# A change to a kernel

A Trainium2 kernel in Tile for eight cores. Each change is traced through the code before it is run; then its result is given, and at the end why.

## The inputs

From the reference program:

~~~python
kernel_name = 'mk_adaln_ffn_d1_seqx_r8_b13512'
~~~

The reference program's inputs, by name, type and shape, before any split over the cores:

~~~text
x: bfloat16 [32, 32, 256]
cond_2048: bfloat16 [32, 256]
L0_cond_coupling: bfloat16 [256, 256]
L0_cond_bias: bfloat16 [256]
L0_ffn_router_w: bfloat16 [256, 32]
L0_ffn_w_gate: bfloat16 [32, 256, 96]
L0_ffn_w_up: bfloat16 [32, 256, 96]
L0_ffn_w_down: bfloat16 [32, 96, 256]
L0_ffn_ws_gate: bfloat16 [256, 512]
L0_ffn_ws_up: bfloat16 [256, 512]
L0_ffn_ws_down: bfloat16 [512, 256]
~~~

## The kernel

This version passes the check below. Lines that stand in the diff are not repeated here, as marked.

~~~python
import concourse.bass as bass
import concourse.tile as tile
from concourse import mybir
from concourse.dve_ops import TENSOR_ADD_SAT
F32 = mybir.dt.float32
BF16 = mybir.dt.bfloat16
ALU = mybir.AluOpType
ACT = mybir.ActivationFunctionType
T, NB, H, NJ = 32, 4, 256, 2
DT, EPS, ALPHA, BETA, CLAMP = 0.01, 0.08, 0.7, 0.8, 20.0
# ... lines 11 to 17 stand in the diff
    c = DT * EPS / 2.0
    b = BETA
    p2 = dict(pi=1 - c * b, Q=c / 600, R2=0.0, R3=0.0, R4=0.0)
    p3 = {k: (1.0 if k == "pi" else 0.0) + (c / 200 if k == "R2" else 0.0) - c * b * p2[k] for k in p2}
    p4 = {k: (1.0 if k == "pi" else 0.0) + (2 * c / 200 if k == "R3" else 0.0) - 2 * c * b * p3[k] for k in p2}
    w = {k: (p2[k] + 2 * p3[k] + (1 - c * b) * p4[k] - (1.0 if k == "pi" else 0.0)) / 3 for k in p2}
    w["R4"] += c / 300
    sd2 = dict(pi=-1.0, Q=1 / 3, R2=0.0, R3=0.0, R4=0.0)
    sd3 = {k: -p2[k] for k in p2}
    sd3["Q"] += 1 / 3
    sd4 = {k: -p3[k] for k in p2}
    sd4["Q"] += 1 / 6
    sda = {k: -p4[k] + 2 * sd4[k] for k in p2}
    sda["Q"] -= 1 / 3
    sda["R2"] += 1.0
    sda["R3"] += 2.0
    ps = w["R4"]
    w = {k: (v if k == "pi" else v / ps) for k, v in w.items()}
    for r in (sd2, sd3, sd4, sda):
        r["pi"] *= ps
    return dict(sd2=sd2, sd3=sd3, sd4=sd4, sda=sda, w=w), ps
class Feeder:
    def __init__(self):
        self.q = {"pe": [], "act": [], "dve": [], "pool": [], "sp": []}
        self.now = 0
    def add(self, eng, cost, fn, deps=()):
        item = dict(eng=eng, cost=cost, fn=fn, deps=list(deps), at=None)
        self.q[eng].append(item)
        return item
    def ready(self, item, lag):
        return all(d["at"] is not None and self.now - d["at"] >= lag * (2 if d["eng"] == "pe" else 1) for d in item["deps"])
    def feed(self, eng, budget):
        q = self.q[eng]
        while q and q[0]["cost"] <= budget and self.ready(q[0], 1):
            item = q.pop(0)
            item["fn"]()
            item["at"] = self.now
            budget -= item["cost"]
        self.q["sp"] and self.drain_one("sp")
    def drain_one(self, eng):
        q = self.q[eng]
        if q and self.ready(q[0], 0):
            item = q.pop(0)
            item["fn"]()
            item["at"] = self.now
            return True
        return False
    def drain(self):
        while any(self.q.values()):
            moved = False
            for eng in ("pe", "act", "dve", "pool", "sp"):
                moved = self.drain_one(eng) or moved
            assert moved, {k: len(v) for k, v in self.q.items()}
def kernel(tc, ins, outs):
    nc = tc.nc
    out = outs[0]
    x, cond = ins["x"], ins["cond_2048"]
    coup, bias = ins["L0_cond_coupling"], ins["L0_cond_bias"]
    eng = mybir.EngineType
    LC, PS = linear_coefs()
    PLO, PHI = (-CLAMP - ALPHA / BETA) / PS, (CLAMP - ALPHA / BETA) / PS
    with (
        tc.sbuf_pool(name="const", bufs=1) as cp,
        tc.sbuf_pool(name="work", bufs=3) as wp,
        tc.sbuf_pool(name="ffn", bufs=2) as fp,
        tc.tile_pool(name="dram", bufs=2, space=bass.MemoryType.DRAM) as dp,
    ):
        xt = cp.tile([128, H], BF16, name="xt")
        cb = cp.tile([5, H], BF16, name="cb")
        cr = cp.tile([128, NJ, H], BF16, name="cr")
        nc.sync.dma_start(out=cb[0:4, :], in_=cond[:, :])
# ... lines 89 to 94 stand in the diff
        wd = cp.tile([128, NK, H], BF16, name="wd")
        sg_w = cp.tile([128, NJ, NS], BF16, name="sg_w")
        su_w = cp.tile([128, NJ, NS], BF16, name="su_w")
        sd_w = cp.tile([128, 4, H], BF16, name="sd_w")
        nc.sync.dma_start(out=rwb[:], in_=ins["L0_ffn_router_w"][:, :].rearrange("(j p) e -> p j e", p=128))
        for e0 in (0, 16):
            for w, src in ((wg, "L0_ffn_w_gate"), (wu, "L0_ffn_w_up")):
                for j in range(NJ):
                    nc.sync.dma_start(out=w[:, j, e0 * NI:(e0 + 16) * NI].rearrange("p (e i) -> p e i", i=NI),
                                      in_=ins[src][e0:e0 + 16, j * 128:(j + 1) * 128, :].rearrange("e p i -> p e i"))
            k0 = e0 * NI // 128
            nc.sync.dma_start(out=wd[:, k0:k0 + NK // 2, :],
                              in_=ins["L0_ffn_w_down"][:, :, :].rearrange("e i h -> (e i) h").rearrange("(k p) h -> p k h", p=128)[:, k0:k0 + NK // 2, :])
        nc.sync.dma_start(out=sg_w[:], in_=ins["L0_ffn_ws_gate"][:, :].rearrange("(j p) s -> p j s", p=128))
        nc.sync.dma_start(out=su_w[:], in_=ins["L0_ffn_ws_up"][:, :].rearrange("(j p) s -> p j s", p=128))
        nc.sync.dma_start(out=sd_w[:], in_=ins["L0_ffn_ws_down"][:, :].rearrange("(k p) h -> p k h", p=128))
        ident = cp.tile([128, 128], BF16, name="ident")
        nc.gpsimd.memset(ident[:], 0.0)
        nc.gpsimd.affine_select(out=ident[:], in_=ident[:], compare_op=ALU.not_equal, fill=1.0,
                                base=0, pattern=[[-1, 128]], channel_multiplier=1)
        ident2 = cp.tile([128, 128], BF16, name="ident2")
        nc.gpsimd.tensor_scalar(ident2[:], ident[:], 2.0, None, op0=ALU.mult)
        KT = {}
        for key, cols in (("pi", ("sd3", "sd4", "sda", "w")), ("Q", ("sd4", "sda", "w")), ("R2", ("sda", "w"))):
            kt = cp.tile([128, len(cols), 8], F32, name=f"K{key}")
# ... lines 120 to 139 stand in the diff
        with tc.psum_pool(name="pre", bufs=1) as pp:
            for j in range(NJ):
# ... lines 142 to 148 stand in the diff
                for jm in range(NJ):
                    nc.tensor.transpose(pT[:, jm * 128:(jm + 1) * 128], cr[:, jm, jk * 128:(jk + 1) * 128], ident[:])
                nc.vector.tensor_copy(CT[:, jk, :], pT[:])
                nc.vector.tensor_scalar_mul(CT2[:, jk, :], CT[:, jk, :], 2.0)
            for j in range(NJ):
# ... lines 154 to 163 stand in the diff
            nc.vector.memset(zer[:], 0.0)
            for i in range(2):
# ... lines 166 to 310 stand in the diff
                    nc.scalar.copy(yT[:, :, tok], st["O"][:])
                fd.add("act", 150, evac, [p])
            def A(i):
# ... lines 314 to 319 stand in the diff
                                     rhs=Tt[:, jk * 4:jk * 4 + 4], start=False, stop=True, skip_group_check=True)
            def mmF(i, b, Ft, W):
                nc.tensor.matmul(R[i][b][:, 0:8], lhsT=W[:], rhs=Ft[:], start=False, stop=True, skip_group_check=True)
            def passes(i, Tt, Ft):
                mmT(i, 1, Tt, CT)
                mmT(i, 0, Tt, CT)
                mmF(i, 0, Ft, ident)
            def stt(o, in0, sc, in1):
                nc.vector.scalar_tensor_tensor(o, in0=in0, scalar=sc, op0=ALU.mult, in1=in1, op1=ALU.add)
            def tanh(src, U):
                Tt = wp.tile([128, 8], BF16, name="Tt")
                nc.scalar.activation(Tt[:], src, ACT.Tanh, scale=1.0 / U)
                fd.feed("act", 500)
                return Tt
            def fsq(src, U):
                s = wp.tile([128, 8], F32, name="s")
                nc.vector.scalar_tensor_tensor(s[:], in0=src, scalar=-1.0 / (3.0 * U ** 3), op0=ALU.mult, in1=src, op1=ALU.mult)
                return s
            def ffin(s, src, U, extra=0.0, dt=BF16, name="Ft"):
                Ft = wp.tile([128, 8], dt, name=name)
                nc.vector.scalar_tensor_tensor(Ft[:], in0=s[:], scalar=1.0 / U + extra, op0=ALU.add, in1=src, op1=ALU.mult)
                return Ft
            def w8(name):
                return wp.tile([128, 8], F32, name=name)
            def lin(name, key, cols, src, base):
                m = wp.tile([128, cols, 8], F32, name=f"m{key}")
                nc.gpsimd.tensor_tensor(m[:], KT[key][:], src.unsqueeze(1).broadcast_to((128, cols, 8)), op=ALU.mult)
                o = wp.tile([128, cols, 8], F32, name=name)
                nc.gpsimd.tensor_tensor(o[:], m[:], base, op=ALU.add)
                return o
            def l0(t, pi):
                m = wp.tile([128, 4, 8], F32, name="L0")
                nc.gpsimd.tensor_tensor(m[:], KT["pi"][:], pi.unsqueeze(1).broadcast_to((128, 4, 8)), op=ALU.mult)
                nc.gpsimd.tensor_tensor(m[:, 0:3, :], m[:, 0:3, :], ehat[:, t].rearrange("p c j b -> p c (j b)"), op=ALU.add)
                return m
            def e1(t):
                return ehat[:, t, 0].rearrange("p j b -> p (j b)")
            def advance(o, bank, F):
# ... lines 358 to 364 stand in the diff
            stt(D(1), pi0[:], LC["sd2"]["pi"], e1(0))
            L0 = l0(0, pi0[:])
# ... lines 367 to 378 stand in the diff
                for b in (1, 0):
                    stt(R[0][b][:, 0:8], Q, LC["sd3"]["Q"], L0[:, 0, :])
                L1 = lin("L1", "Q", 3, Q, L0[:, 1:4, :])
                fd.feed("pool", 130)
                passes(1, T1, F1)
                fd.feed("pe", 13)
                fd.now += 1
                T2 = tanh(A(1), 200.0)
                R2 = w8("R2")
                advance(R2[:], 1, X1[:])
                gap()
                s = fsq(R2[:], 200.0)
                gap()
                F2 = ffin(s, R2[:], 200.0)
                for b in (1, 0):
                    stt(R[1][b][:, 0:8], R2[:], LC["sd4"]["R2"], L1[:, 0, :])
                L2 = lin("L2", "R2", 2, R2[:], L1[:, 1:3, :])
                fd.feed("pool", 130)
                passes(0, T2, F2)
                fd.feed("pe", 13)
                fd.now += 1
                T3 = tanh(A(0), 200.0)
                R3 = w8("R3")
                advance(R3[:], 0, F2[:])
                gap()
                s = fsq(R3[:], 200.0)
                gap()
                F3 = ffin(s, R3[:], 200.0)
                for b in (1, 0):
                    stt(R[0][b][:, 0:8], R3[:], LC["sda"]["R3"], L2[:, 0, :])
                w3 = w8("w3")
                stt(w3[:], R3[:], LC["w"]["R3"], L2[:, 1, :])
                passes(1, T3, F3)
                for b in (1, 0):
                    mmT(0, b, T3, CT2)
                    mmF(0, b, F3, ident2)
                fd.feed("pool", 130)
                fd.feed("pe", 4)
                fd.now += 1
                T4 = tanh(A(1), 100.0)
                R4 = w8("R4")
                advance(R4[:], 1, F3[:])
                gap()
                s = fsq(R4[:], 100.0)
                if t < T - 1:
                    pn = w8("pn")
                    nc.vector.custom_op(TENSOR_ADD_SAT, out=pn[:], in0=R4[:], in1=w3[:], s0=PHI, s1=PLO)
                F4 = ffin(s, R4[:], 100.0)
                if t < T - 1:
                    g1 = w8("g1")
                    stt(g1[:], pn[:], LC["sd2"]["pi"], e1(t + 1))
                    stt(D(1), pn[:], LC["sd2"]["pi"], e1(t + 1))
                    L0 = l0(t + 1, pn[:])
                fd.feed("pool", 130)
                passes(0, T4, F4)
# ... lines 434 to 454 stand in the diff
~~~

## The check

Each version is built for the chip and then run in the instruction-level simulator with its race detector on. The run must end, and the outputs must be finite and agree with the reference within bounds. A version can fail by a data race, a semaphore race, a deadlock, NaN or inf, wrong values, a read of memory that it has not written, or a refusal by the build. The simulator fills memory that was never written with NaN and refuses most reads of bytes that still belong to an earlier tile. Tile gives a tile its slot at its first write; tiles of one tag take their slots in the order in which the code first writes them, while other ready work may be reordered; a deadlock over slots is found when the kernel is built. The race detector takes semaphore waits and drains, with what follows from them, as order. Queue order serves between TensorE's matmuls and transposes, except in the row-tile case below; on another engine it does not order a compute instruction's write after an earlier compute instruction's read, whatever the distance. It also counts as data races, when nothing orders them, two engines on one PSUM bank and 32-partition quadrant, reads included; two matmuls from different row tiles of one tiling mode into one bank and quadrant; and two Pool instructions in which different Q7 cores both read or both write the same 16 partitions, the cores being counted from each operand's start partition. A wait on an engine's compute instruction covers its earlier compute instructions. Most reads of SBUF or PSUM bytes last written under another tensor's name are refused, padding included.

## Change 1, to the kernel above

~~~diff
--- before.py
+++ after.py
@@ -11,7 +11,7 @@
 SHARD = ("core_a", "core_b", "hbm")
 NE, NI, NS = 32, 96, 512
 NK = NE * NI // 128
-CH = 8
+BOUNDS = (0, 8, 16, 24, 32)
 def input_shard_spec():
     return {"x": (SHARD, None, None), "cond_2048": (SHARD, None)}
 def linear_coefs():
@@ -89,6 +89,8 @@
         nc.scalar.dma_start(out=cr[:], in_=coup[:, :].rearrange("(j m) k -> m j k", m=128))
         nc.sync.dma_start(out=cb[4:5, :], in_=bias[None, :])
         nc.sync.dma_start(out=xt[:], in_=x[:, :, :].rearrange("b t h -> t b h"))
+        xtl = cp.tile([(T - BOUNDS[-2]) * NB, H], BF16, name="xtl")
+        nc.scalar.dma_start(out=xtl[:], in_=x[:, BOUNDS[-2]:T, :].rearrange("b t h -> t b h"))
         rwb = cp.tile([128, NJ, NE], BF16, name="rwb")
         wg = cp.tile([128, NJ, NE * NI], BF16, name="wg")
         wu = cp.tile([128, NJ, NE * NI], BF16, name="wu")
@@ -120,20 +122,33 @@
             for i, col in enumerate(cols):
                 nc.gpsimd.memset(kt[:, i, :], LC[col][key])
             KT[key] = kt
-        sel = cp.tile([128, NK, 128], BF16, name="sel")
-        cwT = [cp.tile([128, CH * NB], BF16, name=f"cwT{i}") for i in range(2)]
-        for i in range(2):
-            nc.gpsimd.memset(cwT[i][:], 0.0)
-        rw = cp.tile([128, NJ, 128], F32, name="rw")
-        nc.gpsimd.memset(rw[:], 0.0)
+        emask = cp.tile([128, 8], BF16, name="emask")
+        base = cp.tile([128, 3 * 128], BF16, name="base")
+        nc.gpsimd.memset(emask[:], 1.0)
+        nc.gpsimd.memset(base[:], 1.0)
+        for mul, b0 in ((1, 0), (-1, 1)):
+            nc.gpsimd.affine_select(out=emask[:], in_=emask[:], compare_op=ALU.is_ge, fill=0.0, base=3 * b0,
+                                    pattern=[[-4 * mul, 8]], channel_multiplier=mul)
+            nc.gpsimd.affine_select(out=base[:], in_=base[:], compare_op=ALU.is_ge, fill=0.0, base=(NI - 1) * b0,
+                                    pattern=[[mul, 384]], channel_multiplier=-NI * mul)
+        rep4 = cp.tile([128, 32, 4], BF16, name="rep4")
+        nc.vector.tensor_copy(rep4[:], ident[:, 0:4].unsqueeze(1).broadcast_to((128, 32, 4)))
+        sel = cp.tile([128, 3, 128], BF16, name="sel")
+        cws = [(cp.tile([32, NE], BF16, name=f"cwz{i}"), cp.tile([128, 8, 32], BF16, name=f"cwm{i}")) for i in range(2)]
+        for z, m in cws:
+            nc.vector.memset(z[:], 0.0)
+            nc.vector.memset(m[:], 0.0)
+        rw = cp.tile([128, NJ, NE], F32, name="rw")
         CT = cp.tile([128, NJ, H], BF16, name="CT")
         CT2 = cp.tile([128, NJ, H], BF16, name="CT2")
         ehat = cp.tile([128, T, 3, NJ, NB], F32, name="ehat")
-        qtr = cp.tile([128, T + 1, 8], F32, name="qtr")
+        qtr = cp.tile([128, NJ, T + 33, NB], F32, name="qtr")
+        nc.gpsimd.memset(qtr[:, :, 1:, :], 0.0)
         qb = cp.tile([128, NJ, T, NB], BF16, name="qb")
         yT = cp.tile([128, NJ, T * NB], BF16, name="yT")
         bcol = cp.tile([128, NJ], F32, name="bcol")
         pi0 = cp.tile([128, 8], F32, name="pi0")
+        q0 = cp.tile([128, 8], F32, name="q0")
         warm = cp.tile([128, 1], F32, name="warm")
         nc.vector.memset(warm[:], 0.0)
         nc.scalar.activation(warm[:], warm[:], ACT.Silu)
@@ -142,7 +157,7 @@
                 pc = pp.tile([128, 6], BF16, name=f"pc{j}")
                 nc.tensor.transpose(pc[:, 0:5], cb[0:5, j * 128:(j + 1) * 128], ident[0:5, 0:5])
                 nc.vector.tensor_scalar(pi0[:, j * 4:j * 4 + 4], pc[:, 0:4], 1.0 / PS, -ALPHA / BETA / PS, op0=ALU.mult, op1=ALU.add)
-                nc.vector.tensor_scalar_mul(qtr[:, 0, j * 4:j * 4 + 4], pc[:, 0:4], 600.0)
+                nc.vector.tensor_scalar_mul(q0[:, j * 4:j * 4 + 4], pc[:, 0:4], 600.0)
                 nc.vector.tensor_scalar_add(bcol[:, j:j + 1], pc[:, 4:5], -ALPHA / BETA)
             for jk in range(NJ):
                 pT = pp.tile([128, H], BF16, name=f"pT{jk}")
@@ -154,10 +169,12 @@
                 px = pp.tile([128, 128], BF16, name=f"px{j}")
                 nc.tensor.transpose(px[:], xt[:, j * 128:(j + 1) * 128], ident[:])
                 nc.vector.tensor_scalar_add(ehat[:, :, 0, j, :], px[:].rearrange("p (t b) -> p t b", b=NB), bcol[:, j:j + 1])
-            for t0, t1 in ((0, 4), (4, T)):
-                nc.gpsimd.tensor_copy(ehat[:, t0:t1, 1], ehat[:, t0:t1, 0])
-                nc.gpsimd.tensor_scalar(ehat[:, t0:t1, 2], ehat[:, t0:t1, 0], 3.0, None, op0=ALU.mult)
-            nc.gpsimd.tensor_copy(rw[:, :, 0:NE], rwb[:])
+            nc.gpsimd.tensor_copy(ehat[:, 0:2, 1], ehat[:, 0:2, 0])
+            nc.gpsimd.tensor_scalar(ehat[:, 0:2, 2], ehat[:, 0:2, 0], 3.0, None, op0=ALU.mult)
+            nc.gpsimd.tensor_copy(rw[:], rwb[:])
+            pse = pp.tile([128, 384], F32, name="pse")
+            nc.tensor.matmul(pse[:], lhsT=rep4[:].rearrange("p g a -> p (g a)"), rhs=base[:], start=True, stop=True)
+            nc.scalar.copy(sel[:].rearrange("p m r -> p (m r)"), pse[:])
         with tc.psum_pool(name="scan", bufs=1) as sp, tc.manual_schedule(engines={eng.PE, eng.Activation, eng.DVE, eng.Pool}):
             R = [[sp.tile([128, 512], F32, name=f"R{i}{b}") for b in range(2)] for i in range(2)]
             zer = cp.tile([128, 8], BF16, name="zer")
@@ -166,145 +183,167 @@
                 for b in range(2):
                     nc.tensor.matmul(R[i][b][:, 0:8], lhsT=ident[:], rhs=zer[:], start=True, stop=True)
             fd = Feeder()
-            def build_sel(k0):
+            def ehat_part(ta, tb, c):
                 def f():
-                    v = sel[:, k0:k0 + 3, :]
-                    nc.gpsimd.memset(v, 1.0)
-                    for base, mul in ((128 * k0, 1), (NI - 1 - 128 * k0, -1)):
-                        nc.gpsimd.affine_select(out=v, in_=v, compare_op=ALU.is_ge, fill=0.0, base=base,
-                                                pattern=[[128 * mul, 3], [mul, 128]], channel_multiplier=-NI * mul)
+                    nc.scalar.activation(ehat[:, ta:tb, c], ehat[:, ta:tb, 0], ACT.Copy, scale=3.0 if c == 2 else 1.0)
                 return f
-            for k0 in range(0, NK, 3):
-                fd.add("pool", 130, build_sel(k0))
-            def chunk(c, tail):
-                NT = CH * NB
-                tok = slice(c * NT, (c + 1) * NT)
+            for ta, tb in ((2, 7), (7, 12), (12, 17), (17, 22), (22, 27), (27, T)):
+                for c in (1, 2):
+                    fd.add("act", 240, ehat_part(ta, tb, c))
+            def route(NT, rows, lgp, cwz, cwm, tl):
+                st = {}
+                def mk(name, shape, dt=F32):
+                    st[name] = tl(shape, dt, name)
+                    return st[name]
+                def r_max():
+                    nc.vector.max(mk("m8", [32, 8])[rows, :], lgp()[rows, 0:NE])
+                def r_nm():
+                    nc.vector.tensor_scalar_mul(mk("nm", [32, 1])[rows, :], st["m8"][rows, 0:1], -0.5 / 600.0)
+                def r_th():
+                    nc.scalar.activation(mk("th", [32, NE])[rows, :], lgp()[rows, 0:NE], ACT.Tanh, bias=st["nm"][rows, :], scale=0.5 / 600.0)
+                def r_dn():
+                    nc.vector.tensor_scalar(mk("dn", [32, NE])[rows, :], st["th"][rows, :], -1.0, 1.0, op0=ALU.mult, op1=ALU.add)
+                def r_rc():
+                    nc.vector.reciprocal(mk("rc", [32, NE])[rows, :], st["dn"][rows, :])
+                def r_ex():
+                    nc.vector.scalar_tensor_tensor(mk("ex", [32, NE])[rows, :], in0=st["th"][rows, :], scalar=1.0, op0=ALU.add, in1=st["rc"][rows, :], op1=ALU.mult)
+                def r_em():
+                    nc.vector.scalar_tensor_tensor(mk("em", [32, NE])[rows, :], in0=lgp()[rows, 0:NE], scalar=st["m8"][rows, 3:4], op0=ALU.is_ge,
+                                                   in1=st["ex"][rows, :], op1=ALU.mult)
+                def r_ss():
+                    nc.vector.reduce_sum(mk("ss", [32, 1])[rows, :], st["em"][rows, :], axis=mybir.AxisListType.X)
+                def r_rs():
+                    nc.vector.reciprocal(mk("rs", [32, 1])[rows, :], st["ss"][rows, :])
+                def r_cw():
+                    nc.vector.tensor_scalar(cwz[rows, :], st["em"][rows, :], st["rs"][rows, :], None, op0=ALU.mult)
+                def r_tr():
+                    nc.vector.transpose(mk("cwT", [32, 32], BF16)[:], cwz[:])
+                def r_cm():
+                    nc.vector.tensor_tensor(cwm[0:32, :, 0:NT], st["cwT"][:, 0:NT].unsqueeze(1).broadcast_to((32, 8, NT)),
+                                            emask[0:32, :].unsqueeze(2).broadcast_to((32, 8, NT)), op=ALU.mult)
+                return [("dve", r_max), ("dve", r_nm), ("act", r_th), ("dve", r_dn), ("dve", r_rc), ("dve", r_ex), ("dve", r_em),
+                        ("dve", r_ss), ("dve", r_rs), ("dve", r_cw), ("dve", r_tr), ("dve", r_cm)]
+            def mm_logits(dst, t0):
+                for j in range(NJ):
+                    nc.tensor.matmul(dst, lhsT=qtr[:, j, t0 + 1:t0 + 33, :].rearrange("p t b -> p (t b)"), rhs=rw[:, j, :], start=(j == 0), stop=(j == NJ - 1))
+            def mm_bcast(dst, cwm, m, NT):
+                nc.tensor.matmul(dst, lhsT=sel[:, m, :], rhs=cwm[:, :, 0:NT], start=True, stop=True)
+            def mm_gu(G, U, kind, i, cols, qbc):
+                for dst, we, ws in ((G, wg, sg_w), (U, wu, su_w)):
+                    for j in range(NJ):
+                        w = (we if kind == "e" else ws)[:, j, i * 128:(i + 1) * 128]
+                        nc.tensor.matmul(dst[:, cols], lhsT=w, rhs=qbc[j], start=(j == 0), stop=(j == NJ - 1))
+            TILES = [("s", k) for k in range(4)] + [("e", 3 * g + m) for m in range(3) for g in range(8)]
+            def chunk(c):
+                t0, t1 = BOUNDS[c], BOUNDS[c + 1]
+                NT = (t1 - t0) * NB
+                tok = slice(t0 * NB, t1 * NB)
+                rows = slice(0, NT)
                 qbc = [qb[:, j, :, :].rearrange("p t b -> p (t b)")[:, tok] for j in range(NJ)]
+                cwz, cwm = cws[c % 2]
                 st = {}
                 def conv(j):
                     def f():
-                        e = nc.vector if tail else nc.gpsimd
-                        e.tensor_scalar(qb[:, j, c * CH:(c + 1) * CH, :], qtr[:, c * CH + 1:(c + 1) * CH + 1, j * 4:j * 4 + 4],
-                                        1.0 / 600.0, None, op0=ALU.mult)
-                    return f
-                i_conv = [fd.add("dve" if tail else "pool", 1, conv(j)) for j in range(NJ)]
+                        nc.scalar.activation(qb[:, j, t0:t1, :], qtr[:, j, t0 + 1:t1 + 1, :], ACT.Copy, scale=1.0 / 600.0)
+                    return f
+                i_conv = [fd.add("act", 190, conv(j)) for j in range(NJ)]
                 def logits():
-                    st["lgT"] = sp.tile([128, NT], F32, name="lgT")
-                    for j in range(NJ):
-                        nc.tensor.matmul(st["lgT"][:], lhsT=rw[:, j, :], rhs=qtr[:, c * CH + 1:(c + 1) * CH + 1, j * 4:j * 4 + 4],
-                                         start=(j == 0), stop=(j == NJ - 1))
-                def tl(name, shape, dt=F32):
-                    st[name] = fp.tile(shape, dt, name=name)
-                    return st[name]
-                def r1():
-                    nc.vector.tensor_scalar_mul(tl("lt", [32, NT])[:], st["lgT"][0:32, :], 1.0 / 600.0)
-                def r2():
-                    nc.vector.transpose(tl("lg", [32, NE])[:], st["lt"][:])
-                def r3():
-                    nc.vector.max(tl("m8", [32, 8])[:], st["lg"][:])
-                def r4():
-                    nc.vector.tensor_scalar_mul(tl("nm", [32, 1])[:], st["m8"][:, 0:1], -0.5)
-                def r5():
-                    nc.scalar.activation(tl("th", [32, NE])[:], st["lg"][:], ACT.Tanh, bias=st["nm"][:], scale=0.5)
-                def r6():
-                    nc.vector.tensor_scalar(tl("dn", [32, NE])[:], st["th"][:], -1.0, 1.0, op0=ALU.mult, op1=ALU.add)
-                def r7():
-                    nc.vector.reciprocal(tl("rc", [32, NE])[:], st["dn"][:])
-                def r8():
-                    nc.vector.scalar_tensor_tensor(tl("ex", [32, NE])[:], in0=st["th"][:], scalar=1.0, op0=ALU.add, in1=st["rc"][:], op1=ALU.mult)
-                def r9():
-                    nc.vector.scalar_tensor_tensor(tl("em", [32, NE])[:], in0=st["lg"][:], scalar=st["m8"][:, 3:4], op0=ALU.is_ge,
-                                                   in1=st["ex"][:], op1=ALU.mult)
-                def r10():
-                    nc.vector.reduce_sum(tl("ss", [32, 1])[:], st["em"][:], axis=mybir.AxisListType.X)
-                def r11():
-                    nc.vector.reciprocal(tl("rs", [32, 1])[:], st["ss"][:])
-                def r12():
-                    nc.vector.tensor_scalar(tl("cw", [32, NE], BF16)[:], st["em"][:], st["rs"][:], None, op0=ALU.mult)
-                def r13():
-                    nc.vector.transpose(cwT[c % 2][0:NE, :], st["cw"][:])
-                def bcast(k0, n):
-                    def f():
-                        if k0 == 0:
-                            tl("cbc", [128, NK * NT], BF16)
+                    st["lg"] = sp.tile([128, 512], F32, name="lgT")
+                    mm_logits(st["lg"][:, 0:NE], t0)
+                def bcast(m):
+                    def f():
+                        if m == 0:
+                            st["cbc"] = fp.tile([128, NK * NT], BF16, name="cbc")
                         st["cbp"] = sp.tile([128, 512], F32, name="lgT")
-                        for k in range(k0, k0 + n):
-                            nc.tensor.matmul(st["cbp"][:, (k - k0) * NT:(k - k0 + 1) * NT], lhsT=sel[:, k, :], rhs=cwT[c % 2][:], start=True, stop=True)
-                    return f
-                def bevac(k0, n):
-                    def f():
-                        nc.scalar.copy(st["cbc"][:, k0 * NT:(k0 + n) * NT], st["cbp"][:, 0:n * NT])
-                    return f
-                p = fd.add("pe", 6, logits)
-                for r in (r1, r2, r3, r4):
-                    p = fd.add("dve", 100, r, [p])
-                p = fd.add("act", 150, r5, [p])
-                for r in (r6, r7, r8, r9, r10, r11, r12, r13):
-                    p = fd.add("dve", 100, r, [p])
+                        mm_bcast(st["cbp"][:, 0:8 * NT], cwm, m, NT)
+                    return f
+                def bevac(m):
+                    def f():
+                        nc.scalar.copy(st["cbc"][:, m * 8 * NT:(m + 1) * 8 * NT], st["cbp"][:, 0:8 * NT])
+                    return f
+                half = len(TILES) // 2
+                groups = [TILES[:half], TILES[half:]]
+                gs = [{}, {}]
                 i_cb = []
-                for k0 in (0, 8, 16):
-                    p = fd.add("pe", 8, bcast(k0, 8), [p])
-                    p = fd.add("act", 270, bevac(k0, 8), [p])
-                    i_cb.append(p)
-                groups = [[("s", k) for k in range(4)] + [("e", k) for k in range(12)], [("e", k) for k in range(12, 24)]]
                 last_read = []
                 downs = []
-                for gi, grp in enumerate(groups):
-                    n = len(grp) * NT
-                    g = {}
-                    def gu(slot, kind, i, g=g):
-                        def f():
-                            if slot == 0:
-                                g["G"] = sp.tile([128, 512], F32, name="G")
-                                g["U"] = sp.tile([128, 512], F32, name="U")
-                            for dst, we, ws in ((g["G"], wg, sg_w), (g["U"], wu, su_w)):
-                                for j in range(NJ):
-                                    w = (we if kind == "e" else ws)[:, j, i * 128:(i + 1) * 128]
-                                    nc.tensor.matmul(dst[:, slot * NT:(slot + 1) * NT], lhsT=w, rhs=qbc[j],
-                                                     start=(j == 0), stop=(j == NJ - 1))
-                        return f
-                    ig = [fd.add("pe", 4, gu(s_, k_, i_), i_conv + last_read) for s_, (k_, i_) in enumerate(grp)]
-                    def silu(g=g, n=n):
-                        g["sg"] = fp.tile([128, 512], BF16, name="sg")
-                        nc.scalar.activation(g["sg"][:, 0:n], g["G"][:, 0:n], ACT.Silu)
-                    def cpu(g=g, n=n):
-                        g["ub"] = fp.tile([128, 512], BF16, name="ub")
-                        nc.scalar.copy(g["ub"][:, 0:n], g["U"][:, 0:n])
-                    i_s = fd.add("act", 480, silu, ig)
-                    i_u = fd.add("act", 480, cpu, ig)
+                def gu(gi, slot):
+                    def f():
+                        if slot == 0:
+                            gs[gi]["G"] = sp.tile([128, 512], F32, name="G")
+                            gs[gi]["U"] = sp.tile([128, 512], F32, name="U")
+                        mm_gu(gs[gi]["G"], gs[gi]["U"], *groups[gi][slot], slice(slot * NT, (slot + 1) * NT), qbc)
+                    return f
+                def silu(gi):
+                    def f():
+                        n = len(groups[gi]) * NT
+                        gs[gi]["sg"] = fp.tile([128, 512], BF16, name="sg")
+                        nc.scalar.activation(gs[gi]["sg"][:, 0:n], gs[gi]["G"][:, 0:n], ACT.Silu)
+                    return f
+                def cpu(gi):
+                    def f():
+                        n = len(groups[gi]) * NT
+                        gs[gi]["ub"] = fp.tile([128, 512], BF16, name="ub")
+                        nc.scalar.copy(gs[gi]["ub"][:, 0:n], gs[gi]["U"][:, 0:n])
+                    return f
+                def mulc(gi, s0, s1):
+                    def f():
+                        g = gs[gi]
+                        if "sc" not in g:
+                            g["sc"] = fp.tile([128, 512], BF16, name="sc")
+                        k0 = gi * half + s0 - 4
+                        nc.vector.tensor_tensor(g["sc"][:, s0 * NT:s1 * NT], g["sg"][:, s0 * NT:s1 * NT],
+                                                st["cbc"][:, k0 * NT:(k0 + s1 - s0) * NT], op=ALU.mult)
+                    return f
+                def mulh(gi, s0, s1):
+                    def f():
+                        g = gs[gi]
+                        if "h" not in g:
+                            g["h"] = fp.tile([128, 512], BF16, name="h")
+                        src = g["sc"] if groups[gi][s0][0] == "e" else g["sg"]
+                        nc.vector.tensor_tensor(g["h"][:, s0 * NT:s1 * NT], src[:, s0 * NT:s1 * NT], g["ub"][:, s0 * NT:s1 * NT], op=ALU.mult)
+                    return f
+                def down(gi, s0, s1):
+                    def f():
+                        for slot in range(s0, s1):
+                            if gi == 0 and slot == 0:
+                                st["O"] = sp.tile([128, NJ, NT], F32, name="O")
+                            kind, i = groups[gi][slot]
+                            w = wd if kind == "e" else sd_w
+                            for j in range(NJ):
+                                nc.tensor.matmul(st["O"][:, j, :], lhsT=w[:, i, j * 128:(j + 1) * 128],
+                                                 rhs=gs[gi]["h"][:, slot * NT:(slot + 1) * NT],
+                                                 start=(gi == 0 and slot == 0 and j == 0), stop=(gi == 1 and slot == half - 1),
+                                                 skip_group_check=True)
+                    return f
+                p = fd.add("pe", 6, logits)
+                for e_, r in route(NT, rows, lambda: st["lg"], cwz, cwm, lambda sh, dt, nm: fp.tile(sh, dt, name=nm)):
+                    p = fd.add(e_, 100 if e_ == "dve" else 150, r, [p])
+                i_cw = p
+                for gi in range(2):
+                    ig = [fd.add("pe", 4, gu(gi, s_), i_conv + last_read) for s_ in range(half)]
+                    i_s = fd.add("act", 480, silu(gi), ig)
+                    i_u = fd.add("act", 480, cpu(gi), ig)
                     last_read = [i_s, i_u]
-                    PW = 4 * NT
-                    for c0 in range(0, n, PW):
-                        def mulc(c0=c0, g=g, grp=grp):
-                            if "sc" not in g:
-                                g["sc"] = fp.tile([128, 512], BF16, name="sc")
-                            k0 = grp[c0 // NT][1]
-                            e = nc.vector if tail else nc.gpsimd
-                            e.tensor_tensor(g["sc"][:, c0:c0 + PW], g["sg"][:, c0:c0 + PW], st["cbc"][:, k0 * NT:k0 * NT + PW], op=ALU.mult)
-                        def mulh(c0=c0, g=g, grp=grp):
-                            if "h" not in g:
-                                g["h"] = fp.tile([128, 512], BF16, name="h")
-                            src = g["sc"] if grp[c0 // NT][0] == "e" else g["sg"]
-                            nc.vector.tensor_tensor(g["h"][:, c0:c0 + PW], src[:, c0:c0 + PW], g["ub"][:, c0:c0 + PW], op=ALU.mult)
+                    if gi == 0:
+                        prev = i_cw
+                        for m in range(3):
+                            prev = fd.add("pe", 8, bcast(m), [prev])
+                            prev = fd.add("act", 20 + NT * 8, bevac(m), [prev])
+                            i_cb.append(prev)
+                    s0 = 0
+                    while s0 < half:
+                        kind = groups[gi][s0][0]
+                        s1 = s0 + 1
+                        while s1 < half and s1 - s0 < 4 and groups[gi][s1][0] == kind:
+                            s1 += 1
                         dm = [i_s, i_u]
-                        if grp[c0 // NT][0] == "e":
-                            dm = [fd.add("dve" if tail else "pool", 130, mulc, [i_s] + i_cb), i_u]
-                        ih = fd.add("dve", 130, mulh, dm)
-                        def down(s0, g=g, grp=grp, first=(gi == 0), last=(gi == 1)):
-                            def f():
-                                if first and s0 == 0:
-                                    st["O"] = sp.tile([128, NJ, NT], F32, name="O")
-                                for slot in (s0, s0 + 1):
-                                    kind, i = grp[slot]
-                                    w = wd if kind == "e" else sd_w
-                                    for j in range(NJ):
-                                        nc.tensor.matmul(st["O"][:, j, :], lhsT=w[:, i, j * 128:(j + 1) * 128],
-                                                         rhs=g["h"][:, slot * NT:(slot + 1) * NT],
-                                                         start=(first and slot == 0 and j == 0), stop=(last and slot == len(grp) - 1),
-                                                         skip_group_check=True)
-                            return f
-                        for s0 in (c0 // NT, c0 // NT + 2):
-                            downs.append((down(s0), ih))
+                        if kind == "e":
+                            dm = [fd.add("dve", 130, mulc(gi, s0, s1), [i_s] + i_cb), i_u]
+                        ih = fd.add("dve", 130, mulh(gi, s0, s1), dm)
+                        for a in range(s0, s1, 2):
+                            downs.append((down(gi, a, min(a + 2, s1)), ih))
+                        s0 = s1
                 for fn, dep in downs:
                     p = fd.add("pe", 4, fn, [dep])
                 def evac():
@@ -314,6 +353,8 @@
                 return R[i][0][:, 0:8]
             def D(i):
                 return R[i][1][:, 0:8]
+            def v3(ap):
+                return ap.rearrange("p (j b) -> p j b", b=NB)
             def mmT(i, b, Tt, W):
                 for jm, jk in ((0, 0), (1, 0), (0, 1), (1, 1)):
                     nc.tensor.matmul(R[i][b][:, jm * 4:jm * 4 + 4], lhsT=W[:, jk, jm * 128:(jm + 1) * 128],
@@ -358,7 +399,7 @@
                 nc.vector.tensor_tensor(o, D(bank), F, op=ALU.add)
             def gap():
                 fd.feed("dve", 130)
-            Q = qtr[:, 0, :]
+            Q = q0[:]
             src = Q
             g1 = w8("g1")
             stt(g1[:], pi0[:], LC["sd2"]["pi"], e1(0))
@@ -367,12 +408,14 @@
             for t in range(T):
                 T1 = tanh(src, 600.0)
                 if t > 0:
-                    Q = qtr[:, t, :]
+                    Q = w8("Q")[:]
                     nc.vector.custom_op(TENSOR_ADD_SAT, out=Q, in0=D(0), in1=F4[:], s0=600.0 * CLAMP, s1=-600.0 * CLAMP)
                 gap()
-                if t > 0 and t % CH == 0:
-                    chunk(t // CH - 1, False)
+                if t in BOUNDS[1:-1]:
+                    chunk(BOUNDS.index(t) - 1)
                 s = fsq(Q, 600.0)
+                if t > 0:
+                    nc.scalar.copy(qtr[:, :, t, :], v3(Q))
                 stt(A(1), Q, LC["sd2"]["Q"], g1[:])
                 F1 = ffin(s, Q, 600.0)
                 X1 = ffin(s, Q, 600.0, extra=LC["sd2"]["Q"], dt=F32, name="X1")
@@ -434,21 +477,78 @@
                 fd.feed("pe", 13)
                 fd.now += 1
                 src = A(0)
-            nc.vector.custom_op(TENSOR_ADD_SAT, out=qtr[:, T, :], in0=D(0), in1=F4[:], s0=600.0 * CLAMP, s1=-600.0 * CLAMP)
+            nc.vector.custom_op(TENSOR_ADD_SAT, out=qtr[:, :, T, :], in0=v3(D(0)), in1=v3(F4[:]), s0=600.0 * CLAMP, s1=-600.0 * CLAMP)
             print("left", {k: len(v) for k, v in fd.q.items()})
             fd.drain()
-            chunk(T // CH - 1, True)
-            fd.drain()
-            res = cp.tile([128, H], BF16, name="res")
+            NTE = BOUNDS[-2] * NB
+            res1 = cp.tile([128, H], BF16, name="res1")
             for j in range(NJ):
                 po = sp.tile([128, 128], BF16, name=("G", "U")[j])
-                nc.tensor.transpose(po[:], yT[:, j, :], ident[:])
-                nc.vector.tensor_tensor(res[:, j * 128:(j + 1) * 128], po[:], xt[:, j * 128:(j + 1) * 128], op=ALU.add)
-        every = cp.tile([128, 8, H], BF16, name="every")
-        with tc.collective(replica_groups=[list(range(8))], shared_outs=[every[:]], sems=1) as cc:
-            (recv,) = cc.sems
-            inc = cc.remote_dma_broadcast_einops(every[:], res[:], remote_sem=recv, repeat="R p f -> S p R f")
-            cc.wait_inc(recv, inc, acquire=[every[:]])
-        for r in range(8):
-            e = nc.sync if r % 2 == 0 else nc.scalar
-            e.dma_start(out=out[r * 4:(r + 1) * 4, :, :].rearrange("b t h -> t b h"), in_=every[:, r, :])
+                nc.tensor.transpose(po[0:NTE, :], yT[:, j, 0:NTE], ident[:])
+                nc.vector.tensor_tensor(res1[0:NTE, j * 128:(j + 1) * 128], po[0:NTE, :], xt[0:NTE, j * 128:(j + 1) * 128], op=ALU.add)
+            t0 = BOUNDS[-2]
+            NT = (T - t0) * NB
+            rows = slice(0, NT)
+            nc.vector.tensor_scalar(qb[:, :, t0:T, :], qtr[:, :, t0 + 1:T + 1, :], 1.0 / 600.0, None, op0=ALU.mult)
+            qbc = [qb[:, j, t0:T, :].rearrange("p t b -> p (t b)") for j in range(NJ)]
+            lg = sp.tile([128, 512], F32, name="lgT")
+            mm_logits(lg[:, 0:NE], t0)
+            cwz, cwm = cws[1]
+            rt = route(NT, rows, lambda: lg, cwz, cwm, lambda sh, dt, nm: fp.tile(sh, dt, name=nm))
+            for _, r in rt:
+                r()
+            cbc = fp.tile([128, NK * NT], BF16, name="cbc")
+            gsz = (10, 9, 9)
+            banks = [(R[0][0], R[0][1]), (R[1][0], R[1][1]), (sp.tile([128, 512], F32, name="G"), sp.tile([128, 512], F32, name="U"))]
+            O = sp.tile([128, NJ, NT], F32, name="O")
+            i0 = 0
+            hs = []
+            for gi, n in enumerate(gsz):
+                G, U = banks[gi]
+                grp = TILES[i0:i0 + n]
+                i0 += n
+                for s_, (kind, i) in enumerate(grp):
+                    mm_gu(G, U, kind, i, slice(s_ * NT, (s_ + 1) * NT), qbc)
+                sg = fp.tile([128, 512], BF16, name="sg")
+                nc.scalar.activation(sg[:, 0:n * NT], G[:, 0:n * NT], ACT.Silu)
+                for m in ((), (0, 1), (2,))[gi]:
+                    cbp = sp.tile([128, 512], F32, name="lgT")
+                    mm_bcast(cbp[:, 0:8 * NT], cwm, m, NT)
+                    nc.scalar.copy(cbc[:, m * 8 * NT:(m + 1) * 8 * NT], cbp[:, 0:8 * NT])
+                hs.append((grp, sg, U, fp.tile([128, 512], BF16, name="uc"), fp.tile([128, 512], BF16, name="hl", bufs=3)))
+            Z = sp.tile([128, 512], F32, name="lgT")
+            first = True
+            for gi, (grp, sg, U, uc, h) in enumerate(hs):
+                ns = sum(k == "s" for k, _ in grp)
+                n = len(grp)
+                if ns:
+                    nc.vector.tensor_tensor(h[:, 0:ns * NT], sg[:, 0:ns * NT], U[:, 0:ns * NT], op=ALU.mult)
+                k0 = (0, 6, 15)[gi]
+                nc.vector.tensor_tensor(uc[:, ns * NT:n * NT], U[:, ns * NT:n * NT], cbc[:, k0 * NT:(k0 + n - ns) * NT], op=ALU.mult)
+                nc.vector.tensor_tensor(h[:, ns * NT:n * NT], sg[:, ns * NT:n * NT], uc[:, ns * NT:n * NT], op=ALU.mult)
+                for s_, (kind, i) in enumerate(grp):
+                    w = wd if kind == "e" else sd_w
+                    hc = h[:, s_ * NT:(s_ + 1) * NT]
+                    if gi < 2:
+                        for j in range(NJ):
+                            nc.tensor.matmul(O[:, j, :], lhsT=w[:, i, j * 128:(j + 1) * 128], rhs=hc, start=(first and j == 0),
+                                             stop=(gi == 1 and s_ == n - 1), skip_group_check=True)
+                        first = False
+                    else:
+                        nc.tensor.matmul(Z[0:NT, 0:H], lhsT=hc, rhs=w[:, i, :], start=(s_ == 0), stop=False, skip_group_check=True)
+                if gi == 1:
+                    yl = cp.tile([128, NJ, NT], BF16, name="yl")
+                    nc.scalar.copy(yl[:], O[:])
+            for j in range(NJ):
+                nc.tensor.matmul(Z[0:NT, j * 128:(j + 1) * 128], lhsT=yl[:, j, :], rhs=ident[:], start=False, stop=True, skip_group_check=True)
+            res2 = cp.tile([32, H], BF16, name="res2")
+            nc.vector.tensor_tensor(res2[0:NT, :], Z[0:NT, 0:H], xtl[0:NT, :], op=ALU.add)
+        every = [cp.tile([n, 8, H], BF16, name=f"every{i}") for i, n in enumerate((NTE, NT))]
+        for i, (src, n, ta, tb) in enumerate(((res1, NTE, 0, t0), (res2, NT, t0, T))):
+            with tc.collective(replica_groups=[list(range(8))], shared_outs=[every[i][:]], sems=1) as cc:
+                (recv,) = cc.sems
+                inc = cc.remote_dma_broadcast_einops(every[i][:], src[0:n, :], remote_sem=recv, repeat="R p f -> S p R f")
+                cc.wait_inc(recv, inc, acquire=[every[i][:]])
+            for r in range(8):
+                e = nc.sync if r % 2 == 0 or i == 0 else nc.scalar
+                e.dma_start(out=out[r * 4:(r + 1) * 4, ta:tb, :].rearrange("b t h -> t b h"), in_=every[i][:, r, :])
~~~

### Trace

1. Hunks in order.
- `BOUNDS` replaces `CH`.
- `xtl` (32 rows) is loaded on the scalar queue.
- `emask`, `base`, `rep4`, a smaller `sel`, and `cws` replace the old `sel` and `cwT`. `rw` shrinks to 32 columns. `qtr` becomes `[128, 2, 65, 4]`, and `q0` appears.
- The pre pool gains `pse`. `ehat` components 1 and 2 go to ACT feeder items from t=2.
- `route` puts tokens on partitions, and `chunk` uses two groups of 14 tiles.
- `Q` is a work tile copied into `qtr` by ACT.
- The last chunk becomes straight code on banks `R`, `G`, `U`, `O` and `lgT`.
- Two collectives replace one.

2. Does the new `sel` pick the right expert? `emask` keeps p-4g >= 0 and 3-p+4g >= 0, so p is in 4g..4g+3. `base` keeps c in 96p..96p+95; within 384 columns only p = 0..3 survive. `rep4[p,g,a]` is 1 where p == a, so `pse[q,c] = base[q%4, c]`. Then `sel[q,m,r]` is 1 where (128m+r)//96 == q%4. Tile 3g+m has rows 384g+128m+r, hence expert 4g+(128m+r)//96. With `cwm` masked to p in 4g..4g+3, the sum is exactly that expert's weight. Rows 32 and up of `cwm` are zero from `memset(m[:], 0.0)`.

3. PSUM room: pre has pc0, pc1, pT0, pT1, px0, px1 and pse, 7 banks; pse is 1536 bytes. Scan has four R, lgT, G, U and O, 8 banks. The tail `po` reuses the names G and U. No ninth bank is asked for.

4. Is any `qtr` slot read unwritten? `mm_logits` reads t0+1..t0+32; the tail with t0=24 reads 25..56 of 65. `nc.gpsimd.memset(qtr[:, :, 1:, :], 0.0)` covers them. Slot 0 stays unwritten and no printed line reads it; the start uses `q0`, written for both j from `pc`. Later values in the window land only in logits rows 32 and up, and `rows` is 0..31.

5. Does the chunk read slot t1 before it is written? At t=8, `chunk(0)` only queues items; `fsq` does not feed; `nc.scalar.copy(qtr[:, :, t, :], v3(Q))` comes next, before any `fd.feed`. So the copy precedes conv and logits in program order. Later copies into the window are writes after reads that Tile tracks by semaphore, and PE issues logits before them without needing them.

6. Does `ehat` arrive in time? `l0(t+1)` at t=1 reads ehat t=2. Each `tanh` feeds ACT 500, which takes two items of 240 with no dependencies. The first tanh of t=0 emits (2,7), the next (7,12); all six parts are out by t=1's second tanh. Times 0 and 1 are filled in the pre phase.

7. Route arithmetic: z = 0.5/600*(lg-max), (1+tanh z)/(1-tanh z) = exp((lg-max)/600). The mask compares the same PSUM words as the max found, fourth largest. `r_max` and `r_em` each have one PSUM tensor input. `transpose` of the 32x32 `cwz` gives expert by token. ACT's `r_th` and DVE share the lgT bank, but the steps are chained by data through `nm` and `th`.

8. Indices of the chunk: 28 tiles, half 14, 448 columns, under 512. Group 0 is 4 shared and experts 0..9; `k0 = gi * half + s0 - 4` gives 0, 4, 8. Group 1 gives 10, 14, 18, 22, the last piece two wide, ending at 24. `cbc` column 8m+g matches the order of `TILES`.

9. Can slots deadlock in the fixed engine order? The feeder's queues are FIFO. Chunk c+1's silu stands behind its `r_th`, which needs its `r_nm`, behind every mulh of chunk c, so both old sg tiles have their readers emitted. Logits of c+1 stand behind downs of c, which follow bevac through mulc. `bcast(m)` waits for `bevac(m-1)`. Chunk c+1 rewrites G, U and O only after downs and evac of c. No item precedes its own slot's release.

10. Tail: three `sg` tiles share two slots, the sharpest place. ACT order is silu0, silu1, cbc copies m=0 and m=1, silu2, copy m=2, yl. Silu2 waits for sg0's readers on DVE. Those need U in R[0][1] and cbc columns 0..5, all in m=0, copied before silu2. DVE reaches them straight after route, so the slot frees. PE meanwhile runs group 2's matmuls and bcast 2, which needs copy m=1 only. Then Z waits for copy m=2, after silu2. `uc` has three tiles on two slots, but uc0 is read before uc2 is written. `hl` asks for three. The circle does not close.

11. Tail values: k0 = 0, 6, 15 with 6, 9, 9 expert tiles; group 2 ends at 24. `O` starts once with j=0; j=1 finds its bits clear and overwrites, as the Trainium skill's PSUM page states for `first_mm` over the whole bank. Z starts at s_==0 over 32 rows; `yl` through `ident` then adds, its bits being set on columns 0..255. Read of Z is rows 0..31, columns 0..255, all written.

12. R banks as G and U: `mm_gu` opens each slot with start and closes it at j=1 before the next start, so clearing the bank loses only finished groups' bits. The last scan reads of R are earlier in program order and Tile tracks them.

13. Operands: `v3` makes `[128,2,4]` views for the last custom op, F4 and D(0) both 8 wide. The fp32 logits have both operands F32. DVE inputs all start at partition 0, so the quadrant hazard on the VectorE page does not arise. Added Pool work starts at partition 0, core by core in place.

14. Output: res1 rows 0..95 are written and sent; `po[0:NTE]` likewise. xtl holds times 24..31 in (t b) order, matching Z's rows. The `out` regions 0:24 and 24:32 are disjoint. How the builder pairs the second collective's semaphore with the first is not in the printed lines; each has its own `sems=1` and its own `every` tile. SBUF growth is partly offset by `sel`.

15. Forecast: no fault was found. The riskiest new access is the third `sg` tile on two slots, closed by `for m in ((), (0, 1), (2,))[gi]:`, which puts the m=0 copy ahead of silu2. The remaining doubt is in the two back-to-back collectives and builder rules for the new operand shapes. The version should pass.

Verdict before the run: it passes the check (chance of passing: 77 in 100).

### Result

The version passed the check.

## Why change 1 passed

A near version was refused by the build:

~~~text
AssertionError: In a pool, same tags must have the same bufs, align_bytes and offset, but bufs 3 != 2 or align_bytes 32 != 32 or offset None != None for h
~~~

From that version to this one:

~~~diff
--- before.py
+++ after.py
@@ -516,5 +516,5 @@
                     mm_bcast(cbp[:, 0:8 * NT], cwm, m, NT)
                     nc.scalar.copy(cbc[:, m * 8 * NT:(m + 1) * 8 * NT], cbp[:, 0:8 * NT])
-                hs.append((grp, sg, U, fp.tile([128, 512], BF16, name="uc"), fp.tile([128, 512], BF16, name="h", bufs=3)))
+                hs.append((grp, sg, U, fp.tile([128, 512], BF16, name="uc"), fp.tile([128, 512], BF16, name="hl", bufs=3)))
             Z = sp.tile([128, 512], F32, name="lgT")
             first = True
~~~

The easiest place to break was the tail's down-projection operand. In `chunk`, `mulh` already creates `fp.tile([128, 512], BF16, name="h")`, and pool `ffn` is opened with `bufs=2`, so that tag has 2 slots. The tail walks three groups and asks for three tiles.

The near version wrote `name="h", bufs=3` there, and the builder refused it: "same tags must have the same bufs", with "bufs 3 != 2" and "for h". The message names the tag but not the two calls; the printed code of the near version has only two tiles named `h` in `fp`, `mulh`'s and the tail's.

Here the line reads `name="hl", bufs=3`, so the three tail tiles form a tag of their own and `h` keeps its 2 slots. The rule is the message's.

The other reused tags in `fp` take no `bufs` argument: `sg` keeps 2 slots although the tail makes three tiles. That holds because `((), (0, 1), (2,))[gi]` puts the copy for m=0 before the third Silu, so the readers of the first `sg` tile can finish. PSUM holds too: four `R` banks plus `lgT`, `G`, `U` and `O` make 8.

On a chip. No chip run of this version is shown, and a pass in the simulator leaves that open.

The trace in hindsight. Step 10 decided most: it placed three `sg` tiles on two slots and followed the release. On `hl` it says only "`hl` asks for three" and never asks why the name differs from `h`, the point the near version broke on. Step 8 is false in "4 shared and experts 0..9": those are ten expert tiles at list positions 0..9, tiles 0, 3, ..., 21, 1, 4. Step 5 is false in "PE issues logits before them" for later chunks: chunk 1's logits stand behind chunk 0's downs, and by the feeder's lags the last of those comes no earlier than t=17, after the copy into slot 17; it is harmless, since that slot reaches only logits rows 32 and up. These counts recompute: 448 columns, `qtr` slots 25..56 of 65, k0 of 0, 6, 15. The pass settles, for build and simulator, step 14's doubt over the two collectives and step 15's over operand shapes. Step 14's pairing rested on unprinted builder behaviour.

To carry over. When a change adds a tile to an existing pool with its own `bufs`, look for every other tile of that tag in the pool: the counts must agree, or the new tile needs a different tag, here through a different name.
